# A change to a kernel

A Trainium2 kernel in raw Bass. Each change is traced through the code before it is run; then its result is given, and at the end why.

## The inputs

From the reference program:

~~~python
kernel_name = 'mk_flamingo_gated_d2_seqx_r8_c5c51d'
~~~

The reference program's inputs, by name, type and shape:

~~~text
x: float32 [128, 64, 128]
ctx_1024: float32 [128, 64, 128]
mask_1x1xSxS2_ik0: int32 [1, 1, 64, 64]
g_xattn: float32 [2]
g_ffn: float32 [2]
L0_xattn_Wq: float32 [128, 128]
L0_xattn_bq: float32 [128]
L0_xattn_Wk: float32 [128, 128]
L0_xattn_bk: float32 [128]
L0_xattn_Wv: float32 [128, 128]
L0_xattn_bv: float32 [128]
L0_xattn_Wo: float32 [128, 128]
L0_xattn_bo: float32 [128]
L0_ffn_gate_w: float32 [128, 4]
L0_ffn_gate_b: float32 [4]
L0_ffn_dp_w1: float32 [128, 64]
L0_ffn_dp_b1: float32 [64]
L0_ffn_dp_w2: float32 [64, 1]
L0_ffn_dp_b2: float32 [1]
L0_ffn_ew1: float32 [4, 128, 256]
L0_ffn_eb1: float32 [4, 256]
L0_ffn_ew2: float32 [4, 256, 128]
L0_ffn_eb2: float32 [4, 128]
L1_xattn_Wq: float32 [128, 128]
L1_xattn_bq: float32 [128]
L1_xattn_Wk: float32 [128, 128]
L1_xattn_bk: float32 [128]
L1_xattn_Wv: float32 [128, 128]
L1_xattn_bv: float32 [128]
L1_xattn_Wo: float32 [128, 128]
L1_xattn_bo: float32 [128]
L1_ffn_w1: float32 [512, 128]
L1_ffn_conv_w: float32 [512, 1, 3]
L1_ffn_conv_b: float32 [512]
L1_ffn_w2: float32 [128, 512]
~~~

## The kernel

This version passes the check below. Parts that the changes do not touch are left out, as marked.

~~~python
import math
import concourse.bass as bass
from concourse import mybir
from contextlib import ExitStack
F32 = mybir.dt.float32
BF16 = mybir.dt.bfloat16
F32R = mybir.dt.float32r
I32 = mybir.dt.int32
ALU = mybir.AluOpType
ACT = mybir.ActivationFunctionType
AX = mybir.AxisListType
P = 128
B, S, D = 128, 64, 128
H, HD = 16, 8
BT = P // S
T = B // BT
NPAIR = H // 2
JH, RQ = 4, 4
E, HE = 4, 256
EC = E * HE // P
DPH = 64
G = 4
NG = T // G
GW = E + DPH
F = 512
FC = F // P
TAPS = 3
VW = HD + 1
LN_EPS = 1e-5
Q_EPS = 1e-5
SCALE = 1.0 / math.sqrt(HD)
NEG = 1e30
ROUND = 1.5 * 2.0 ** 23
C_ID, C_ONE, C_J, C_R, C_H, C_TIE, C_THR, C_POW, C_RND, C_EPS, C_NEG = \
    0, 128, 256, 260, 264, 266, 282, 285, 286, 287, 288
C_ALL = 289
def build(nc, a, out):
    with ExitStack() as ctx:
        def sb(name, shape, dt=F32):
            return ctx.enter_context(nc.sbuf_tensor(name, shape, dt))
        def sem(name):
            return ctx.enter_context(nc.semaphore(name))
        bank = [ctx.enter_context(nc.psum_tensor(f"bank{i}", [P, 512], F32)) for i in range(8)]
# ... lines 44 to 136 left out
        sc_l = sb("sc_l", [P, 1])
# ... lines 138 to 148 left out
        names = """const_in attn_w_in moe_w_in ffn_w_in g_in mask_in
# ... lines 150 to 156 left out
            eb_mult eb_v eb_added y_mm y_v
            x_max h_max sc_v sc_ready sc_late sc_set q1_done xq_ready xq_tr xhi_copied xlo_done xlo_copied conv_mm hpre_done silu_done q2_ready
            q2_tr q2_copied out_mm x_out""".split()
        s = {n: sem(n) for n in names}
        x_in = [sem(f"x_in{i}") for i in range(2)]
        ctx_ld = [sem(f"ctx_ld{i}") for i in range(2)]
        stored = sem("stored")
        def wait(eng, name, value):
            if isinstance(value, int) and value <= 0:
                return
            eng.wait_ge(s[name], value)
        def lead_in(step, first, last, T=T):
            for t in range(first, last + 1):
                step(t, t % 2, lambda k: 0 <= t + k < T)
        def run_tiles(eng, step, lead, lag, lo=2, T=T, first=None, before=(), body=2):
            before = dict(before)
            n = (T - lead - lo) // body
            def straight(first, end):
                for t in range(first, end):
                    if t in before:
                        before[t]()
                    step(t, t % 2, lambda k: 0 <= t + k < T)
            straight(-lead if first is None else first, lo)
            if lo in before:
                before[lo]()
# ... lines 182 to 186 left out
        def x_tile(t):
            return x_all[:, bass.ds(t * D, D)]
        def ln_stats(dve, f, t, par):
            n = LN0[f] + t
            if f == 0:
                dve.wait_ge(x_in[par], (t + (2 - par)) * 8)
            else:
                wait(dve, {2: "y_v", 3: "x_attn"}[f], {2: E * (t + 1), 3: T + t + 1}[f])
            wait(dve, "ln_mv", n - 1)
            dve.bn_stats(ln_st[:, par, :], x_tile(t)).then_inc(s["ln"], 1)
        def ln_mean_ready(dve, f, t):
            n = LN0[f] + t
            wait(dve, "ln_ready", LN_STEPS * (n - 1))
            wait(dve, "ln", n + 1)
        def ln_mean(dve, par):
            dve.bn_aggr(ln_mv[:, par, :], ln_st[:, par, :]).then_inc(s["ln_mv"], 1)
        LN_STEPS = 4
        def ln_rstd(pool, f, t, par):
            n = LN0[f] + t
            m = LN_STEPS * n
            def step(out, a, b, op):
                pool.tensor_tensor(out, a, b, op).then_inc(s["ln_ready"], 1)
            wait(pool, "ln_mv", n + 1)
            wait(pool, "xn_ready", n - 1)
            step(ln_ve[:, par, :], ln_mv[:, par, 1:2], const[:, C_EPS:C_EPS + 1], ALU.add)
            step(ln_nm[:, par, :], ln_mv[:, par, 0:1], const[:, C_NEG:C_NEG + 1], ALU.mult)
            pool.wait_ge(s["ln_ready"], m + 2)
            step(ln_rs[:, par, :], ln_ve[:, par, :], const[:, C_POW:C_POW + 1], ALU.pow)
            pool.wait_ge(s["ln_ready"], m + 3)
            step(ln_nr[:, par, :], ln_nm[:, par, :], ln_rs[:, par, :], ALU.mult)
        def ln_apply(act, f, t, par, free, free_at):
            n = LN0[f] + t
            wait(act, "ln_ready", LN_STEPS * (n + 1))
            wait(act, free, free_at)
            act.activation(xn[:, par, :], x_tile(t), ACT.Identity, bias=ln_nr[:, par, :],
                           scale=ln_rs[:, par, :]).then_inc(s["xn_ready"], 1)
        TERN_DVE = 4
        GATE_STEPS = 16
        block = ctx.enter_context(nc.Block())
        @block.sync
        def _(sp):
            def load(dst, src, name):
                sp.dma_start(dst, src).then_inc(s[name], 16)
            def col(v):
                return v.rearrange("(p o) -> p o", o=1)
            def attention_weights(L):
                for n, w in enumerate("qkvo"):
                    load(w_raw[:, L, n, :], a[f"L{L}_xattn_W{w}"], "attn_w_in")
                for n, w in enumerate("qkv"):
                    load(b_col[:, L, n:n + 1], col(a[f"L{L}_xattn_b{w}"]), "attn_w_in")
                load(bo_row[:, L, :], a[f"L{L}_xattn_bo"].partition_broadcast(P), "attn_w_in")
# ... lines 238 to 243 left out
            def load_ctx(L, t, par):
                wait(sp, "xc_tr", L * T + t - 1)
                sp.dma_start(ctx_in[:, par, :], c_d[bass.ds(t * P, P), :]).then_inc(ctx_ld[par], 16)
            def attention0(t, par, has):
                if has(3):
                    if not isinstance(t, int) or t + 3 >= 2:
                        wait(sp, "ln", t + 2)
                    sp.dma_start(x_all[:, bass.ds((t + 3) * D, D)], x_d[bass.ds((t + 3) * P, P), :])\
                        .then_inc(x_in[1 - par], 16)
                if has(1):
                    load_ctx(0, t + 1, 1 - par)
# ... lines 255 to 276 left out
            def attention1(t, par, has):
                if has(1):
                    load_ctx(1, t + 1, 1 - par)
            run_tiles(sp, attention1, 1, 0)
            def store(t, par, has):
                wait(sp, "x_out", t + 1)
                sp.dma_start(o_d[bass.ds(t * P, P), :], x_tile(t)).then_inc(stored, 16)
            run_tiles(sp, store, 0, 0)
            sp.wait_ge(stored, 16 * T)
        MOE_LOADS = 10
        @block.gpsimd
        def _(pool):
            pool.memset(x_lo[:], 0.0).then_inc(s["zero_set"], 1)
            pool.wait_ge(s["const_in"], 16)
            def attention(L):
                def step(t, par, has):
                    if has(3):
                        ln_rstd(pool, 2 * L, t + 3, 1 - par)
                    if has(1):
                        n = L * T + t + 1
                        wait(pool, "xn_ready", L * T + t + 2)
                        pool.tensor_tensor(x_tile(t + 1), x_tile(t + 1), bo_row[:, L, :], ALU.add)\
                            .then_inc(s["bo_added"], 1)
                return step
            pool.wait_ge(s["setup_v"], 1)
            def experts(u, par, has):
                def add_biases(k, j):
                    t = G * (u + k) + j
                    wait(pool, "eb_mult", E * (t + 1))
                    wait(pool, "eb_added", t)
                    pool.tensor_tensor(eb_acc[:, :, :], eb_t[:, j % 2, 0:2, :], eb_t[:, j % 2, 2:4, :], ALU.add)\
                        .then_inc(s["eb_v"], 1)
                    pool.wait_ge(s["eb_v"], 2 * t + 1)
                    pool.tensor_tensor(eb_sum[:], eb_acc[:, 0, :], eb_acc[:, 1, :], ALU.add)\
                        .then_inc(s["eb_v"], 1)
                    pool.wait_ge(s["eb_v"], 2 * t + 2)
                    pool.tensor_tensor(x_tile(t), x_tile(t), eb_sum[:], ALU.add).then_inc(s["eb_added"], 1)
                if has(0):
                    add_biases(0, 2)
                    add_biases(0, 3)
                if has(1):
                    add_biases(1, 0)
                    add_biases(1, 1)
                if has(3):
                    m = 4 * (u + 3)
                    def step(out, a, b, op):
                        pool.tensor_tensor(out, a, b, op).then_inc(s["m_ready"], 1)
                    def all_tiles(c):
                        return const[:, c:c + 1].to_broadcast([P, G])
                    wait(pool, "m_mean", G * (u + 4))
                    wait(pool, "m_xn_ready", G * (u + 2))
                    step(m_ve[:, 1 - par, :], m_mv[:, 1 - par, :, 1], all_tiles(C_EPS), ALU.add)
                    step(m_nm[:, 1 - par, :], m_mv[:, 1 - par, :, 0], all_tiles(C_NEG), ALU.mult)
                    pool.wait_ge(s["m_ready"], m + 2)
                    step(m_rs[:, 1 - par, :], m_ve[:, 1 - par, :], all_tiles(C_POW), ALU.pow)
                    pool.wait_ge(s["m_ready"], m + 3)
                    step(m_nr[:, 1 - par, :], m_nm[:, 1 - par, :], m_rs[:, 1 - par, :], ALU.mult)
            attention1 = attention(1)
            w1_flat = f_w1[:].rearrange("p c d -> p (c d)")
            def ternary(w, i):
                k = TERN_DVE + 3 * i
                pool.wait_ge(s["tern"], k)
                pool.tensor_scalar(w, w, f_s[:, 4 + i:5 + i], ROUND, ALU.mult, ALU.add).then_inc(s["tern"], 1)
                pool.wait_ge(s["tern"], k + 1)
                pool.tensor_scalar(w, w, -ROUND, 1.0, ALU.add, ALU.min).then_inc(s["tern"], 1)
                pool.wait_ge(s["tern"], k + 2)
                pool.tensor_scalar(w, w, -1.0, 0.0, ALU.max, ALU.add).then_inc(s["tern"], 1)
            def tap_weights(tap):
                pool.wait_ge(s["tern"], TERN_DVE + 3)
                for c in range(FC):
                    pool.tensor_scalar(f_tap[:, tap, c, :], f_w1[:, c, :], f_cw[:, c, tap:tap + 1], 0.0,
                                       ALU.mult, ALU.add).then_inc(s["tap_ready"], 1)
            run_tiles(pool, attention(0), 3, 0, body=4, before={T - 2: lambda: lead_in(experts, -3, -2, NG)})
            run_tiles(pool, experts, 3, 0, T=NG, first=-1, before={
                NG - 3: lambda: ternary(w1_flat, 0),
                NG - 2: lambda: (lead_in(attention1, -3, -2), ternary(f_w2[:], 1)),
                NG - 1: lambda: (pool.wait_ge(s["setup_v"], 3), lead_in(attention1, -1, -1), tap_weights(0))})
            run_tiles(pool, attention1, 3, 0, first=0, body=4, before={
                0: lambda: tap_weights(1), 1: lambda: tap_weights(2)})
            def ffn(t, par, has):
                o = 1 - par
                if has(4):
                    ln_rstd(pool, 3, t + 4, par)
                if has(2):
                    wait(pool, "q1_done", t + 3)
                    wait(pool, "xq_tr", t + 1)
                if has(-2):
                    wait(pool, "sc_ready", t + 3)
                    wait(pool, "q2_tr", t - 3)
                if has(1):
                    wait(pool, "xhi_copied", t + 2)
                    wait(pool, "xlo_copied", t + 1)
                    pool.tensor_tensor(x_lo[:], x_t[:, o, :], tap_hi[:, o, 1, :, :].rearrange("p b s -> p (b s)"),
                                       ALU.subtract).then_inc(s["xlo_done"], 1)
                if has(2):
                    pool.tensor_scalar(xdq[:, par, :], q1[:], -ROUND, sc_i[:, o, 0:1], ALU.add, ALU.mult)\
                        .then_inc(s["xq_ready"], 1)
                if has(-2):
                    pool.tensor_scalar(q2[:, par, :], hact[:, par, :], sc_q[:, o, 1:2], ROUND, ALU.mult, ALU.add)\
                        .then_inc(s["q2_ready"], 1)
            run_tiles(pool, ffn, 4, 2, lo=4, body=4)
        @block.scalar
        def _(act):
            act.wait_ge(s["g_in"], 32)
            act.activation(tg[:], graw[:], ACT.Tanh).then_inc(s["tanh_done"], 1)
            act.wait_ge(s["tanh_done"], 1)
            def copy_weights(L):
                act.wait_ge(s["w_tr"], L + 1)
                act.activation(w_t[:, L, 0:3, :], bank[5 * L][:, 0:3 * P], ACT.Copy).then_inc(s["w_copied"], 1)
                act.activation(w_t[:, L, 3, :], bank[5 * L][:, 3 * P:], ACT.Copy, scale=tg[:, L:L + 1])\
                    .then_inc(s["w_copied"], 1)
            copy_weights(0)
            def attention(L):
                def step(t, par, has):
                    n = L * T + t
                    o = 1 - par
                    if has(1):
                        wait(act, "xc_tr", n + 2)
                        wait(act, "qkv_mm", n)
                        act.activation(xct[:, o, :, :, :, :].rearrange("p a b c k -> p (a b) c k"),
                                       bank[4][:, 0:2 * P].rearrange("p (a k) -> p a k", k=S).unsqueeze(2)
                                       .to_broadcast([P, 2 * BT, 2, S]), ACT.Copy).then_inc(s["xc_copied"], 1)
                    if has(-2):
                        wait(act, "o_tr", n - 1)
                        wait(act, "wo_mm", n - 2)
                        act.activation(o_t[:], bank[7][:, 0:P], ACT.Identity, bias=b_col[:, L, 2:3])\
                            .then_inc(s["o_copied"], 1)
                    if has(-1):
                        for half in range(2):
                            wait(act, "p_tr", 2 * (n - 1) + half + 1)
                            wait(act, "pv_mm", n - 1)
                            act.activation(prob_t[:, 4 * half:4 * half + 4, :], bank[2 + half][:], ACT.Copy)\
                                .then_inc(s["p_copied"], 1)
                    if has(0):
                        for half in range(2):
                            wait(act, "sub_done", 2 * n + half + 1)
                            v = prob[:, par, half * 512:(half + 1) * 512]
                            act.activation(v, v, ACT.Exp, scale=SCALE).then_inc(s["exp_done"], 1)
                    if has(2):
                        ln_apply(act, 2 * L, t + 2, par, "xc_tr", n + 1)
                return step
            def bias_products(u, par, k, j):
                t = G * (u + k) + j
                wait(act, "eb_v", 2 * (t - 2) + 1)
                for e in range(E):
                    act.activation(eb_t[:, j % 2, e, :], eb2[:, e * P:(e + 1) * P], ACT.Copy,
                                   scale=gwt[:, 1 - par if k else par, j, e:e + 1]).then_inc(s["eb_mult"], 1)
            def experts_hidden(u, par, has):
                o = 1 - par
                def relu(c):
                    wait(act, "hid_mm", EC * u + c + 1)
                    if c == 0:
                        wait(act, "y_mm", G * u)
                    act.activation(hid[:, c, :], bank[c % 4][:], ACT.Relu, bias=eb1[:, c:c + 1])\
                        .then_inc(s["relu_a"], 1)
                if has(0):
                    relu(0)
                    relu(2)
                if has(1):
                    wait(act, "mx_tr", u + 2)
                    wait(act, "gate_mm", u + 1)
                    act.activation(mxt[:], bank[4][:], ACT.Copy).then_inc(s["mx_copied"], 1)
                    wait(act, "hid_mm", EC * u)
                    act.activation(mx_hi[:, o, :], bank[4][:], ACT.Copy).then_inc(s["mx_hi_done"], 1)
                if has(0):
                    relu(4)
                    relu(6)
            def experts_gate(u, par, has):
                if has(0):
                    bias_products(u, par, 0, 2)
                    bias_products(u, par, 0, 3)
                if has(1):
                    wait(act, "gate_v", GATE_STEPS * (u + 1) + 6)
                    act.activation(ge[:], gls[:], ACT.Exp).then_inc(s["exp_gate"], 1)
                if has(2):
                    wait(act, "m_ready", 4 * (u + 3))
                    wait(act, "mx_tr", u + 2)
                    for j in range(G):
                        act.activation(m_xn[:, j, :], x_tile(G * (u + 2) + j), ACT.Identity,
                                       bias=m_nr[:, par, j:j + 1], scale=m_rs[:, par, j:j + 1])\
                            .then_inc(s["m_xn_ready"], 1)
                if has(1):
                    wait(act, "gate_done", u + 2)
                    bias_products(u, par, 1, 0)
                    bias_products(u, par, 1, 1)
            def experts(u, par, has):
                experts_hidden(u, par, has)
                experts_gate(u, par, has)
            def experts_start():
                act.wait_ge(s["moe_w_in"], 16 * MOE_LOADS)
                act.activation(ew1_hi[:].rearrange("p c h -> p (c h)"), ew1[:].rearrange("p e h -> p (e h)"), ACT.Copy)\
                    .then_inc(s["ew1_split"], 1)
                lead_in(experts, -2, -2, NG)
            attention1 = attention(1)
            run_tiles(act, attention(0), 3, 2, body=4, before={
                T - 1: experts_start,
                T: lambda: (copy_weights(1), lead_in(experts_hidden, -1, -1, NG)),
                T + 1: lambda: lead_in(experts_gate, -1, -1, NG)})
            run_tiles(act, experts, 2, 0, T=NG, first=0, before={
                NG - 2: lambda: lead_in(attention1, -3, -2), NG - 1: lambda: lead_in(attention1, -1, -1)})
            def ffn(t, par, has):
                o = 1 - par
                if has(-1):
                    wait(act, "hpre_done", t)
                    wait(act, "h_max", t - 2)
                    wait(act, "q2_ready", t - 2)
                    act.activation(hact[:, o, :], hpre[:, o, :], ACT.Silu).then_inc(s["silu_done"], 1)
                if has(2):
                    wait(act, "sc_ready", t + 3)
                    wait(act, "xq_ready", t + 2)
                    act.activation(q1[:], xn[:, par, :], ACT.Identity, scale=sc_q[:, o, 0:1],
                                   bias=const[:, C_RND:C_RND + 1]).then_inc(s["q1_done"], 1)
                if has(4):
                    wait(act, "q1_done", t + 3)
                    ln_apply(act, 3, t + 4, par, "x_max", t + 3)
                if has(1):
                    wait(act, "xlo_done", t + 2)
                    wait(act, "conv_mm", t)
                    shifted(tap_lo[:, o], x_lo[:], "xlo_copied")
                if has(2):
                    wait(act, "xq_tr", t + 3)
                    wait(act, "xlo_done", t + 1)
                    act.activation(x_t[:, par, :], bank[4][:, 0:P], ACT.Copy)
                    wait(act, "conv_mm", t + 1)
                    shifted(tap_hi[:, par], bank[4][:, 0:P], "xhi_copied")
            def shifted(dst, src, name):
                src = src.rearrange("p (b s) -> p b s", b=BT)
                act.activation(dst[:, 0, :, 1:S], src[:, :, 0:S - 1], ACT.Copy)
                act.activation(dst[:, 1, :, :], src, ACT.Copy)
                act.activation(dst[:, 2, :, 0:S - 1], src[:, :, 1:S], ACT.Copy).then_inc(s[name], 1)
            def ffn_start():
                act.wait_ge(s["xc_tr"], 2 * T)
                act.wait_ge(s["zero_set"], 1)
                for tap in (tap_hi, tap_lo):
                    for par in range(2):
                        act.activation(tap[:, par, 0, :, 0], x_lo[:, 0:BT], ACT.Copy)
                        act.activation(tap[:, par, 2, :, S - 1], x_lo[:, 0:BT], ACT.Copy).then_inc(s["edges_set"], 1)
                lead_in(ffn, -5, -3)
            def copy_ffn_weights():
                for k in range(TAPS):
                    act.wait_ge(s["tap_tr"], k + 1)
                    act.activation(f_wk_hi[:, k, :], bank[k][:], ACT.Copy).then_inc(s["tap_copied"], 1)
                act.wait_ge(s["tap_tr"], TAPS + 1)
                act.activation(f_w2t[:].rearrange("p c d -> p (c d)"), bank[3][:], ACT.Copy)\
                    .then_inc(s["w2t_copied"], 1)
                lead_in(ffn, -1, -1)
            run_tiles(act, attention1, 3, 2, first=0, body=4, before={
                T - 1: ffn_start, T: lambda: lead_in(ffn, -2, -2), T + 1: copy_ffn_weights})
            run_tiles(act, ffn, 5, 1, lo=4, first=0, body=4)
        @block.vector
        def _(dve):
            dve.wait_ge(s["const_in"], 16)
            dve.tensor_copy(ident16[:], ident).then_inc(s["ident16_done"], 1)
            for par in range(2):
                for b in range(BT):
                    dve.tensor_copy(vb[:, par, :, b, :, HD:VW],
                                    const[:, C_H:C_H + 2].unsqueeze(1).unsqueeze(3).to_broadcast([P, NPAIR, 2, 1]))\
                        .then_inc(s["ones_set"], 1)
            dve.wait_ge(s["attn_w_in"], 16 * 8)
            dve.wait_ge(s["tanh_done"], 1)
            def scale_bo(L):
                dve.tensor_scalar(bo_row[:, L, :], bo_row[:, L, :], tg[:, L:L + 1], None, ALU.mult)\
                    .then_inc(s["setup_v"], 1)
            scale_bo(0)
            dve.tensor_copy(q_mask[:, 0, :, :], const[:, C_R:C_R + RQ].unsqueeze(2).to_broadcast([P, RQ, P]))\
                .then_inc(s["setup_v"], 1)
            dve.wait_ge(s["setup_v"], 2)
            def masks():
                dve.wait_ge(s["attn_w_in"], 16 * 16)
                scale_bo(1)
                dve.wait_ge(s["mask_in"], 32)
                dve.tensor_scalar(m_keep[:], m_int[:], 0.0, None, ALU.not_equal).then_inc(s["mask_v"], 1)
                dve.wait_ge(s["mask_v"], 1)
                dve.tensor_reduce(m_any[:], m_keep[:], AX.X, ALU.max).then_inc(s["mask_v"], 1)
                dve.wait_ge(s["mask_v"], 2)
                dve.tensor_scalar(m_dead[:], m_any[:], -1.0, 1.0, ALU.mult, ALU.add).then_inc(s["mask_v"], 1)
                dve.tensor_scalar(m_diag[:], const[0:S, C_ID:C_ID + S], m_any[0:S, :], None, ALU.mult)\
                    .then_inc(s["mask_v"], 1)
                dve.wait_ge(s["mask_v"], 4)
                dve.tensor_scalar(m_keep2[:], m_keep[:], m_dead[:], 1.0, ALU.max, ALU.subtract).then_inc(s["mask_v"], 1)
                dve.wait_ge(s["mask_v"], 5)
                dve.tensor_scalar(neg_mask[:], m_keep2[:], NEG, None, ALU.mult).then_inc(s["mask_v"], 1)
            def query_masks():
                dve.wait_ge(s["alive_mm"], 1)
                for r in range(RQ):
                    dve.tensor_scalar(q_mask[:, 1, r, :].rearrange("p (b s) -> p b s", b=BT),
                                      bank[4][:, 0:S].unsqueeze(1).to_broadcast([P, BT, S]),
                                      const[:, C_R + r:C_R + r + 1], None, ALU.mult).then_inc(s["setup_v"], 1)
# ... lines 565 to 629 left out
            def experts(u, par, has):
# ... lines 631 to 633 left out
                def gate(k, ins):
                    ins.then_inc(s["gate_v"], 1)
                def after(k):
                    dve.wait_ge(s["gate_v"], m0 + k)
                def relu(c):
                    wait(dve, "hid_mm", EC * u + c + 1)
                    if c == 1:
                        wait(dve, "y_mm", G * u)
                    dve.tensor_scalar(hid[:, c, :], bank[c % 4][:], eb1[:, c:c + 1], 0.0, ALU.add, ALU.max)\
                        .then_inc(s["relu_v"], 1)
                def combine(j, e):
                    t = G * u + j
                    src = x_tile(t) if e == 0 else y_acc[:, (e - 1) % 2, :]
                    dst = x_tile(t) if e == E - 1 else y_acc[:, e % 2, :]
                    if e == 0:
                        wait(dve, "y_mm", t + 1)
                        wait(dve, "eb_added", t + 1)
                    wait(dve, "y_v", E * t + e)
                    dve.scalar_tensor_tensor(out=dst, in0=bank[6 + j % 2][:, e * P:(e + 1) * P],
                                             scalar=gwt[:, par, j, e:e + 1], in1=src, op0=ALU.mult, op1=ALU.add)\
                        .then_inc(s["y_v"], 1)
                def per_tile(v, n):
                    return v[:].unsqueeze(2).to_broadcast([P, G, n])
# ... lines 657 to 743 left out
                        combine(2, e)
                if has(3):
                    wait(dve, "m_ready", 4 * (u + 2))
                    wait(dve, "m_ln", G * (u + 4))
                if has(0):
                    combine(3, 0)
                if has(3):
                    for j in range(G):
                        dve.bn_aggr(m_mv[:, o, j, :], m_st[:, o, j, :]).then_inc(s["m_mean"], 1)
                if has(0):
                    for e in range(1, E):
                        combine(3, e)
            def experts_start():
                masks()
                dve.wait_ge(s["moe_w_in"], 16 * MOE_LOADS)
                dve.tensor_scalar(thr[:], const[:, C_THR:C_THR + E - 1], dp_b2[:], None, ALU.subtract)\
                    .then_inc(s["thr_done"], 1)
                lead_in(experts, -3, -2, NG)
            def tern(ins):
                ins.then_inc(s["tern"], 1)
            def weight_sums():
                dve.wait_ge(s["ffn_w_in"], 64)
                dve.tensor_reduce(f_s[:, 0:1], f_w1[:].rearrange("p c d -> p (c d)"), AX.X, ALU.add,
                                  apply_absolute_value=True).then_inc(s["ffn_sum"], 1)
                dve.tensor_reduce(f_s[:, 1:2], f_w2[:], AX.X, ALU.add, apply_absolute_value=True)\
                    .then_inc(s["ffn_sum"], 1)
            def weight_scales():
                query_masks()
                dve.wait_ge(s["sum_mm"], 1)
                tern(dve.tensor_scalar(f_s[:, 2:4], bank[4][:, S:S + 2], 1.0 / (F * D), Q_EPS, ALU.mult, ALU.max))
                dve.wait_ge(s["ew1_split"], 1)
                dve.tensor_tensor(ew1_lo[:].rearrange("p c h -> p (c h)"), ew1[:].rearrange("p e h -> p (e h)"),
                                  ew1_hi[:].rearrange("p c h -> p (c h)"), ALU.subtract).then_inc(s["ew1_split"], 1)
            def experts_lead():
                dve.wait_ge(s["thr_done"], 1)
                lead_in(experts, -1, -1, NG)
            def ffn_scales():
                dve.wait_ge(s["tern"], 1)
                tern(dve.reciprocal(f_s[:, 4:6], f_s[:, 2:4]))
                tern(dve.tensor_scalar(f_cw[:], f_cw[:], f_s[:, 2:3], None, ALU.mult))
                tern(dve.tensor_scalar(f_s[:, 6:7], f_s[:, 3:4], tg[:, 3:4], 1.0 / 127.0, ALU.mult, ALU.mult))
                dve.wait_ge(s["tern"], TERN_DVE)
                dve.tensor_scalar(sc_f[:, 0:1], ones[:, 0:1], 1.0 / 127.0, None, ALU.mult).then_inc(s["sc_set"], 1)
                dve.tensor_scalar(sc_f[:, 1:2], f_s[:, 6:7], 1.0, None, ALU.mult).then_inc(s["sc_set"], 1)
                dve.tensor_scalar(sc_m[:], ones[:, 0:2], 1.0, None, ALU.mult).then_inc(s["sc_set"], 1)
            attention1 = attention(1)
            run_tiles(dve, attention(0), 3, 2, lo=4, body=4, before={
                T - 3: experts_start, T - 2: weight_sums, T - 1: weight_scales, T + 1: experts_lead})
            run_tiles(dve, experts, 3, 0, T=NG, first=0, before={
                NG - 4: ffn_scales,
                NG - 2: lambda: lead_in(attention1, -3, -2),
                NG - 1: lambda: (dve.wait_ge(s["setup_v"], 7), lead_in(attention1, -1, -1))})
            def ffn(t, par, has):
                o = 1 - par
                scales = has(3) or has(-1)
                if has(-3):
                    wait(dve, "q2_tr", t - 2)
                    wait(dve, "out_mm", t - 4)
                    dve.tensor_scalar(q2t[:, o, :], bank[5][:], ROUND, 127.0, ALU.subtract, ALU.min)\
                        .then_inc(s["q2_copied"], 1)
                if has(-4):
                    wait(dve, "out_mm", t - 3)
                    wait(dve, "sc_late", t - 3)
                    dve.scalar_tensor_tensor(out=x_tile(t - 4), in0=bank[6][:, 0:P], scalar=sc_l[:],
                                             in1=x_tile(t - 4), op0=ALU.mult, op1=ALU.add).then_inc(s["x_out"], 1)
                if has(5):
                    ln_stats(dve, 3, t + 5, o)
                if has(3):
                    wait(dve, "xn_ready", 2 * T + t + 4)
                    wait(dve, "sc_v", 2 * (t + 3))
                    dve.tensor_reduce(sc_m[:, 0:1], xn[:, o, :], AX.X, ALU.max, apply_absolute_value=True)\
                        .then_inc(s["x_max"], 1)
                if has(-1):
                    wait(dve, "silu_done", t)
                    dve.tensor_reduce(sc_m[:, 1:2], hact[:, o, :], AX.X, ALU.max, apply_absolute_value=True)\
                        .then_inc(s["h_max"], 1)
                if has(0):
                    wait(dve, "conv_mm", t + 1)
                    wait(dve, "silu_done", t - 1)
                    dve.tensor_tensor(hpre[:, par, :], bank[par][:], f_cb[:], ALU.add).then_inc(s["hpre_done"], 1)
                if scales:
                    if has(5):
                        ln_mean_ready(dve, 3, t + 5)
                    if has(3):
                        wait(dve, "x_max", t + 4)
                    if has(-1):
                        wait(dve, "h_max", t)
                    wait(dve, "sc_ready", t + 3)
                    dve.tensor_scalar(sc_c[:], sc_m[:], Q_EPS, None, ALU.max).then_inc(s["sc_v"], 1)
                if has(5):
                    if not scales:
                        ln_mean_ready(dve, 3, t + 5)
                    ln_mean(dve, o)
                if has(-3):
                    wait(dve, "x_out", t - 3)
                    dve.tensor_scalar(sc_l[:], sc_i[:, par, 1:2], 1.0, None, ALU.mult).then_inc(s["sc_late"], 1)
                if scales:
                    dve.wait_ge(s["sc_v"], 2 * (t + 3) + 1)
                    dve.reciprocal(sc_r[:], sc_c[:]).then_inc(s["sc_v"], 1)
                    if has(1):
                        wait(dve, "xq_ready", t + 2)
                    if has(-3):
                        wait(dve, "sc_late", t - 2)
                    dve.tensor_tensor(sc_i[:, par, :], sc_c[:], sc_f[:], ALU.mult)
                if scales:
                    dve.wait_ge(s["sc_v"], 2 * (t + 3) + 2)
                    if has(1):
                        wait(dve, "q1_done", t + 2)
                    if has(-3):
                        wait(dve, "q2_ready", t - 2)
                    dve.tensor_scalar(sc_q[:, par, :], sc_r[:], 127.0, None, ALU.mult).then_inc(s["sc_ready"], 1)
            def ffn_start():
                dve.wait_ge(s["sc_set"], 3)
                lead_in(ffn, -5, -4)
            def ffn_weights_lower():
                for k in range(TAPS):
                    dve.wait_ge(s["tap_copied"], k + 1)
                    dve.tensor_tensor(f_wk_lo[:, k, :], bank[k][:], f_wk_hi[:, k, :], ALU.subtract)\
                        .then_inc(s["tap_split"], 1)
                lead_in(ffn, -1, -1)
            run_tiles(dve, attention1, 3, 2, lo=4, first=0, body=4, before={
                T - 2: ffn_start, T - 1: lambda: lead_in(ffn, -3, -3), T: lambda: lead_in(ffn, -2, -2),
                T + 1: ffn_weights_lower})
            run_tiles(dve, ffn, 5, 4, lo=4, first=0, body=4)
        @block.tensor
        def _(pe):
            def tr(dst, src):
                return pe.transpose(dst, src, ident)
            pe.wait_ge(s["const_in"], 16)
            def transpose_weights(L):
                pe.wait_ge(s["attn_w_in"], 16 * 8 * (L + 1))
                for n in range(4):
                    last = tr(bank[5 * L][:, n * P:(n + 1) * P], w_raw[:, L, n, :])
                last.then_inc(s["w_tr"], 1)
            transpose_weights(0)
            pe.wait_ge(s["w_copied"], 2)
            pe.wait_ge(s["ident16_done"], 1)
            pe.wait_ge(s["ones_set"], 4)
            def attention(L):
                def step(t, par, has):
                    n = L * T + t
                    o = 1 - par
                    if has(0):
                        wait(pe, "qk_ready", 2 * n + 2)
                        for half in range(2):
                            wait(pe, "sub_done", 2 * n + half - 1)
                            if L == 1:
                                pe.matmul(bank[half][:].rearrange("p (h k) -> p h k", k=S), ident16[:],
                                          neg_mask[:].unsqueeze(1).to_broadcast([P, 8, S]),
                                          start=True, stop=False, skip_group_check=True)
                            for rr in range(2):
                                r = half * 2 + rr
                                for b in range(BT):
                                    q = slice(b * S, (b + 1) * S)
                                    last = pe.matmul(bank[half][q, rr * 256:(rr + 1) * 256], qq[:, par, r, q],
                                                     kj[:, par, :, q], start=(L == 0), stop=True,
                                                     skip_group_check=True)
                            last.then_inc(s["scores_mm"], 1)
                    if has(1):
                        wait(pe, "xn_ready", L * T + t + 2)
                        wait(pe, "xc_copied", n + 1)
                        tr(bank[4][:, 0:P], xn[:, o, :])
                        pe.wait_ge(ctx_ld[o], L * T * 8 + (t + 1 + 1 + par) * 8)
                        tr(bank[4][:, P:2 * P], ctx_in[:, o, :]).then_inc(s["xc_tr"], 1)
                    if has(-2):
                        wait(pe, "o_norm", 2 * (n - 1))
                        wait(pe, "x_attn", n - 2)
# ... lines 911 to 945 left out
            def experts(u, par, has):
                o = 1 - par
                def hidden(c):
                    k = EC * u + c - 4
                    if c == 0:
                        wait(pe, "mx_hi_done", u + 1)
                        wait(pe, "mx_lo_done", u + 1)
                    wait(pe, "relu_a" if c % 2 == 0 else "relu_v", EC // 2 * u + (c - 4) // 2 + 1)
                    hi, lo = mx_hi[:, par, :], mx_lo[:, par, :]
                    pe.matmul(bank[c % 4][:], ew1_hi[:, c, :], hi, start=True, stop=False)
                    pe.matmul(bank[c % 4][:], ew1_hi[:, c, :], lo, start=False, stop=False)
                    pe.matmul(bank[c % 4][:], ew1_lo[:, c, :], hi, start=False, stop=True).then_inc(s["hid_mm"], 1)
# ... lines 958 to 964 left out
                    for j in range(G):
                        last = tr(bank[4][:, j * P:(j + 1) * P], m_xn[:, j, :])
                    last.then_inc(s["mx_tr"], 1)
                if has(0):
                    for c in range(4, EC):
                        hidden(c)
                if has(1):
                    wait(pe, "mx_copied", u + 2)
                    wait(pe, "gate_v", GATE_STEPS * u + 1)
                    for j in range(G):
                        last = pe.matmul(bank[5][:, j * GW:(j + 1) * GW], mxt[:, j * P:(j + 1) * P], gate_w[:],
                                         start=True, stop=True)
                    last.then_inc(s["gate_mm"], 1)
                if has(0):
                    wait(pe, "relu_a", EC // 2 * (u + 1))
                    wait(pe, "relu_v", EC // 2 * (u + 1))
                    for j in range(G):
                        wait(pe, "y_v", E * (G * u + j - 1))
                        for e in range(E):
                            for c in range(2):
                                last = pe.matmul(bank[6 + j % 2][:, e * P:(e + 1) * P],
                                                 hid[:, 2 * e + c, j * P:(j + 1) * P], ew2[:, 2 * e + c, :],
                                                 start=(c == 0), stop=(c == 1))
                        last.then_inc(s["y_mm"], 1)
            def layer1_queries():
                pe.wait_ge(s["xc_copied"], T)
                pe.wait_ge(s["mask_v"], 4)
                pe.matmul(bank[4][:, 0:S], ones[0:S, :], m_diag[:], start=True, stop=True).then_inc(s["alive_mm"], 1)
                pe.wait_ge(s["setup_v"], 7)
                pe.wait_ge(s["ffn_sum"], 2)
                pe.matmul(bank[4][:, S:S + 2], ones, f_s[:, 0:2], start=True, stop=True).then_inc(s["sum_mm"], 1)
            def experts_lead():
                pe.wait_ge(s["v_ready"], 2 * T)
                pe.wait_ge(s["qk_ready"], 2 * T)
                transpose_weights(1)
                pe.wait_ge(s["tern"], 1)
                pe.wait_ge(s["w_copied"], 4)
                lead_in(experts, -1, -1, NG)
            def attention1_lead():
                pe.wait_ge(s["w_copied"], 4)
                pe.wait_ge(s["mx_copied"], NG)
                pe.wait_ge(s["mx_hi_done"], NG)
                pe.wait_ge(s["mx_lo_done"], NG)
                pe.wait_ge(s["gate_v"], GATE_STEPS * (NG - 1) + 1)
                lead_in(attention1, -1, -1)
            attention1 = attention(1)
            run_tiles(pe, attention(0), 3, 2, body=4, before={T - 1: layer1_queries, T: experts_lead})
            pe.wait_ge(s["x_attn"], T)
            pe.wait_ge(s["w_copied"], 4)
            pe.wait_ge(s["tern"], 1)
            pe.wait_ge(s["ew1_split"], 2)
            run_tiles(pe, experts, 2, 0, T=NG, first=0, before={NG - 1: attention1_lead})
            pe.wait_ge(s["y_v"], E * T)
            pe.wait_ge(s["mask_v"], 6)
            def ffn(t, par, has):
                o = 1 - par
                if has(0):
                    wait(pe, "xhi_copied", t + 1)
                    wait(pe, "xlo_copied", t + 1)
                    wait(pe, "hpre_done", t - 1)
                    for tap in range(TAPS):
                        hi = tap_hi[:, par, tap, :, :].rearrange("p b s -> p (b s)")
                        lo = tap_lo[:, par, tap, :, :].rearrange("p b s -> p (b s)")
                        pe.matmul(bank[par][:], hi, f_wk_hi[:, tap, :], start=(tap == 0), stop=False)
                        pe.matmul(bank[par][:], hi, f_wk_lo[:, tap, :], start=False, stop=False)
                        last = pe.matmul(bank[par][:], lo, f_wk_hi[:, tap, :], start=False, stop=(tap == TAPS - 1))
                    last.then_inc(s["conv_mm"], 1)
                if has(-3):
                    wait(pe, "q2_copied", t - 2)
                    wait(pe, "x_out", t - 3)
                    for c in range(FC):
                        last = pe.matmul(bank[6][:, 0:P], q2t[:, o, c * P:(c + 1) * P], f_w2t[:, c, :],
                                         start=(c == 0), stop=(c == FC - 1))
                    last.then_inc(s["out_mm"], 1)
                if has(2):
                    wait(pe, "xq_ready", t + 3)
                    wait(pe, "xhi_copied", t + 2)
                    tr(bank[4][:, 0:P], xdq[:, par, :]).then_inc(s["xq_tr"], 1)
                if has(-2):
                    wait(pe, "q2_ready", t - 1)
                    wait(pe, "q2_copied", t - 2)
                    for c in range(FC):
                        last = tr(bank[5][:, c * P:(c + 1) * P], q2[:, par, c * P:(c + 1) * P])
                    last.then_inc(s["q2_tr"], 1)
            def ffn_weights():
                pe.wait_ge(s["sub_done"], 4 * T)
                pe.wait_ge(s["p_copied"], 4 * T)
                for tap in range(TAPS):
                    pe.wait_ge(s["tap_ready"], FC * (tap + 1))
                    for c in range(FC):
                        last = tr(bank[tap][:, c * P:(c + 1) * P], f_tap[:, tap, c, :])
                    last.then_inc(s["tap_tr"], 1)
                for c in range(FC):
                    last = tr(bank[3][:, c * P:(c + 1) * P], f_w2[:, c * P:(c + 1) * P])
                last.then_inc(s["tap_tr"], 1)
                lead_in(ffn, -1, -1)
            def ffn_lead():
                pe.wait_ge(s["xc_copied"], 2 * T)
                lead_in(ffn, -2, -2)
            run_tiles(pe, attention1, 3, 2, first=0, body=4, before={T: ffn_lead, T + 1: ffn_weights})
            pe.wait_ge(s["x_attn"], 2 * T)
            pe.wait_ge(s["tap_copied"], TAPS)
            pe.wait_ge(s["tap_split"], TAPS)
            pe.wait_ge(s["edges_set"], 4)
            pe.wait_ge(s["w2t_copied"], 1)
            run_tiles(pe, ffn, 5, 4, lo=4, first=0, body=4)
def constants(np):
    c = np.zeros((P, C_ALL), np.float32)
    p = np.arange(P)
    c[:, C_ID:C_ID + P] = np.eye(P)
    c[:, C_ONE:C_ONE + P] = 1
    for j in range(JH):
        c[:, C_J + j] = (p // HD) % JH == j
    for r in range(RQ):
        c[:, C_R + r] = p // (JH * HD) == r
    for h in range(2):
        c[:, C_H + h] = p // S == h
    for e in range(E):
        for f in range(E):
            c[:, C_TIE + e * E + f] = f < e
    for i, v in enumerate((0.75, 1.25, 1.75)):
        z = np.float32(math.log(math.expm1(v)))
        c[:, C_THR + i] = np.nextafter(z, np.float32(2)) if i == 1 else z
    c[:, C_POW] = -0.5
    c[:, C_RND] = ROUND
    c[:, C_EPS] = LN_EPS
    c[:, C_NEG] = -1
    return c
_INS = ['x', 'ctx_1024', 'mask_1x1xSxS2_ik0', 'g_xattn', 'g_ffn'] + [
    f"L{L}_xattn_{w}{c}" for L in range(2) for c in "qkvo" for w in "Wb"] + [
    f"L0_ffn_{n}" for n in ("gate_w", "gate_b", "dp_w1", "dp_b1", "dp_w2", "dp_b2", "ew1", "eb1", "ew2", "eb2")] + [
    f"L1_ffn_{n}" for n in ("w1", "conv_w", "conv_b", "w2")]
def kernel(**inputs):
    import numpy as np
    import concourse.bacc as bacc
    from concourse.bass_utils import run_bass_kernel_spmd
    nc = bacc.Bacc("TRN2", target_bir_lowering=False, num_devices=1)
    arrays, aps = {}, {}
    for name in _INS:
        v = np.ascontiguousarray(inputs[name])
        arrays[f"in_{name}"] = v
        aps[name] = nc.dram_tensor(f"in_{name}", v.shape, mybir.dt.from_np(v.dtype), kind="ExternalInput").ap()
    arrays["in_const"] = constants(np)
    aps["const"] = nc.dram_tensor("in_const", (P, C_ALL), F32, kind="ExternalInput").ap()
    out = nc.dram_tensor("out_x", (B, S, D), F32, kind="ExternalOutput").ap()
# ... lines 1110 to 1113 left out
~~~

## The check

Each version is built for the chip and then run in the instruction-level simulator with its race detector on. The run must end, and the outputs must be finite and agree with the reference within bounds. A version can fail by a data race, a semaphore race, a deadlock, NaN or inf, wrong values, a read of memory that it has not written, or a refusal by the build. The simulator fills memory that was never written with NaN and refuses most reads of bytes that still belong to an earlier tile.

## Change 1, to the kernel above

~~~diff
--- before.py
+++ after.py
@@ -359,13 +359,14 @@
                     ln_rstd(pool, 3, t + 4, par)
                 if has(2):
                     wait(pool, "q1_done", t + 3)
-                    wait(pool, "xq_tr", t + 1)
-                if has(-2):
-                    wait(pool, "sc_ready", t + 3)
-                    wait(pool, "q2_tr", t - 3)
-                if has(1):
-                    wait(pool, "xhi_copied", t + 2)
-                    wait(pool, "xlo_copied", t + 1)
+                else:
+                    if has(-2):
+                        wait(pool, "sc_ready", t + 3)
+                        wait(pool, "q2_tr", t - 3)
+                    if has(1):
+                        wait(pool, "xhi_copied", t + 2)
+                        wait(pool, "xlo_copied", t + 1)
+                if has(1):
                     pool.tensor_tensor(x_lo[:], x_t[:, o, :], tap_hi[:, o, 1, :, :].rearrange("p b s -> p (b s)"),
                                        ALU.subtract).then_inc(s["xlo_done"], 1)
                 if has(2):
@@ -478,7 +479,6 @@
                 o = 1 - par
                 if has(-1):
                     wait(act, "hpre_done", t)
-                    wait(act, "h_max", t - 2)
                     wait(act, "q2_ready", t - 2)
                     act.activation(hact[:, o, :], hpre[:, o, :], ACT.Silu).then_inc(s["silu_done"], 1)
                 if has(2):
@@ -487,17 +487,15 @@
                     act.activation(q1[:], xn[:, par, :], ACT.Identity, scale=sc_q[:, o, 0:1],
                                    bias=const[:, C_RND:C_RND + 1]).then_inc(s["q1_done"], 1)
                 if has(4):
-                    wait(act, "q1_done", t + 3)
-                    ln_apply(act, 3, t + 4, par, "x_max", t + 3)
+                    ln_apply(act, 3, t + 4, par, "q1_done", t + 3)
                 if has(1):
                     wait(act, "xlo_done", t + 2)
-                    wait(act, "conv_mm", t)
+                    if not has(2):
+                        wait(act, "conv_mm", t)
                     shifted(tap_lo[:, o], x_lo[:], "xlo_copied")
                 if has(2):
                     wait(act, "xq_tr", t + 3)
-                    wait(act, "xlo_done", t + 1)
                     act.activation(x_t[:, par, :], bank[4][:, 0:P], ACT.Copy)
-                    wait(act, "conv_mm", t + 1)
                     shifted(tap_hi[:, par], bank[4][:, 0:P], "xhi_copied")
             def shifted(dst, src, name):
                 src = src.rearrange("p (b s) -> p b s", b=BT)
@@ -798,12 +796,11 @@
                 scales = has(3) or has(-1)
                 if has(-3):
                     wait(dve, "q2_tr", t - 2)
-                    wait(dve, "out_mm", t - 4)
                     dve.tensor_scalar(q2t[:, o, :], bank[5][:], ROUND, 127.0, ALU.subtract, ALU.min)\
                         .then_inc(s["q2_copied"], 1)
                 if has(-4):
-                    wait(dve, "out_mm", t - 3)
-                    wait(dve, "sc_late", t - 3)
+                    if not has(-3):
+                        wait(dve, "out_mm", t - 3)
                     dve.scalar_tensor_tensor(out=x_tile(t - 4), in0=bank[6][:, 0:P], scalar=sc_l[:],
                                              in1=x_tile(t - 4), op0=ALU.mult, op1=ALU.add).then_inc(s["x_out"], 1)
                 if has(5):
@@ -824,11 +821,10 @@
                 if scales:
                     if has(5):
                         ln_mean_ready(dve, 3, t + 5)
-                    if has(3):
-                        wait(dve, "x_max", t + 4)
                     if has(-1):
                         wait(dve, "h_max", t)
-                    wait(dve, "sc_ready", t + 3)
+                    else:
+                        wait(dve, "x_max", t + 4)
                     dve.tensor_scalar(sc_c[:], sc_m[:], Q_EPS, None, ALU.max).then_inc(s["sc_v"], 1)
                 if has(5):
                     if not scales:
@@ -847,10 +843,8 @@
                     dve.tensor_tensor(sc_i[:, par, :], sc_c[:], sc_f[:], ALU.mult)
                 if scales:
                     dve.wait_ge(s["sc_v"], 2 * (t + 3) + 2)
-                    if has(1):
+                    if not has(-1) and has(1):
                         wait(dve, "q1_done", t + 2)
-                    if has(-3):
-                        wait(dve, "q2_ready", t - 2)
                     dve.tensor_scalar(sc_q[:, par, :], sc_r[:], 127.0, None, ALU.mult).then_inc(s["sc_ready"], 1)
             def ffn_start():
                 dve.wait_ge(s["sc_set"], 3)
@@ -1019,7 +1013,6 @@
             def ffn(t, par, has):
                 o = 1 - par
                 if has(0):
-                    wait(pe, "xhi_copied", t + 1)
                     wait(pe, "xlo_copied", t + 1)
                     wait(pe, "hpre_done", t - 1)
                     for tap in range(TAPS):
@@ -1038,11 +1031,11 @@
                     last.then_inc(s["out_mm"], 1)
                 if has(2):
                     wait(pe, "xq_ready", t + 3)
-                    wait(pe, "xhi_copied", t + 2)
                     tr(bank[4][:, 0:P], xdq[:, par, :]).then_inc(s["xq_tr"], 1)
                 if has(-2):
                     wait(pe, "q2_ready", t - 1)
-                    wait(pe, "q2_copied", t - 2)
+                    if not has(-3):
+                        wait(pe, "q2_copied", t - 2)
                     for c in range(FC):
                         last = tr(bank[5][:, c * P:(c + 1) * P], q2[:, par, c * P:(c + 1) * P])
                     last.then_inc(s["q2_tr"], 1)
~~~

### Trace

1. Hunks in order. T = B // BT = 64, so ffn runs to step 67 on DVE.
 - Pool ffn: `q1_done` t+3 alone is waited when has(2). The waits on `xq_tr`, `sc_ready`, `q2_tr`, `xhi_copied` and `xlo_copied` go there. Buffers: x_lo, xdq, q2.
 - ACT Silu: `h_max` t-2 goes (hact).
 - ACT ln_apply: `x_max` gives way to `q1_done` (xn).
 - ACT shifted: `conv_mm` t is kept only without has(2); `xlo_done` t+1 and `conv_mm` t+1 go (tap_lo, x_t, tap_hi).
 - DVE q2t: `out_mm` t-4 goes. DVE x_out: `out_mm` t-3 is kept only without has(-3), and `sc_late` t-3 goes (q2t, bank 6, sc_l).
 - DVE scales: one of `h_max`/`x_max`; `sc_ready` goes; sc_q loses `q1_done` when has(-1), and `q2_ready`.
 - PE: two `xhi_copied` waits go; `q2_copied` is kept only without has(-3) (bank 4, bank 5, taps).

2. Does Pool's `q1_done` t+3 cover x_lo for tile t+1? ACT raises it at step t. At step t-1 ACT already issued `shifted(tap_lo...)` (xlo_copied t+1) and `shifted(tap_hi...)` (xhi_copied t+2). The Trainium skill calls the ACT queue strict FIFO, and `shifted` itself increments only on its third copy, so the later increment covers the earlier copies. At t=10, q1_done 13 follows xhi_copied 12 and xlo_copied 11. Covered.

3. Does it cover xdq and q2? ACT step t-1 waited `xq_tr` t+2, above the former t+1. PE raised q2_tr t-3 at its step t-2, before that transpose, and the skill states that matmuls complete in program order. The q1 instruction also waited `sc_ready` t+3, so sc_i and sc_q are there. From t=62 has(2) is false and the old waits return through the `else`. Closed.

4. May Silu at step t overwrite hact[o], last used by tile t-3? `q2_ready` t-2 comes from Pool step t-1, behind q1_done t+2 or an explicit sc_ready t+2. DVE step t-2 raised sc_ready t+2 after h_max t-2. So `h_max` was implied.

5. Is xn[par] free for tile t+4? Its readers are q1 for tile t+2 (q1_done t+3) and the max reduction (x_max t+3). That q1 waited sc_ready t+3, which DVE raises in step t-1 after x_max t+3. At t=-4 and t=-3 both old and new targets are zero or less. Both readers are ordered.

6. tap_lo[o] for tile t+1 needs conv_mm t. With t of 1 or more, Silu in the same ACT step waited `hpre_done` t, and DVE reached that only after conv_mm t. tap_hi[par] for tile t+2 needs conv_mm t+1: `xq_tr` t+3 is raised in PE step t after that step's convolution. The x_t and tap_hi reads by Pool at tile t are covered by the kept `xlo_done` t+2. These hold.

7. PE side. `xlo_copied` t+1 comes from ACT step t-1, and xhi for tile t from step t-2, so the taps are ready. The bank 4 transpose waits `xq_ready` t+3; Pool issued that behind q1_done t+3, hence after xhi_copied t+2, so the ACT read of bank 4 is over. For bank 5, with has(-3) the out matmul in the same step already waited `q2_copied` t-2. No bank conflict appears here.

8. DVE scales. `h_max` t is raised in this step, after x_max t+4 and after the previous step's sc_i and sc_q, so by in-order completion it covers the reads of sc_c and sc_r. At t=-3..0 the `else` uses x_max t+4, which does the same. For sc_q, `silu_done` t implies ACT step t-1's q1_done t+2, and Silu waited q2_ready t-2. With t of 3 or more, scales needs t up to 64, where has(-1) holds. Nothing is lost.

9. DVE q2t and bank 6. `q2_tr` t-2 is raised at PE step t-1, after that step's out matmul (out_mm t-3). This covers both the q2t[o] reuse (out_mm t-4) and the bank 6 read. At t=67 has(-3) is false and `out_mm` 64 is waited explicitly. Ordered.

10. What replaces `sc_late` t-3 before `scalar=sc_l[:]`? sc_l is written by DVE at step t-1 with `dve.tensor_scalar(sc_l[:], ...).then_inc(s["sc_late"], 1)`, bringing the count to t-3. In a middle trip, step t-1 then enters `if scales:` and runs `wait(dve, "sc_late", t - 2)`, which with t-1 is the value t-3. At t=20, step 19 waits sc_late 17. Closed, as long as step t-1 has scales.

11. Does step t-1 have scales at the end? `scales = has(3) or has(-1)` holds up to t=64. The read at t=65 is covered by step 64 (sc_late 62). At step 65, has(3) asks for tile 68 and has(-1) for tile 64: both are false. sc_l is still written there (has(-3), tile 62, sc_late 63), and no wait on it follows.

12. Step 66 waits `q2_tr` 64, writes q2t, then reads sc_l for tile 62. Can q2_tr 64 imply sc_late 63? PE raised it at step 65 after q2_copied 63, x_out 62 and q2_ready 64. DVE writes sc_l at step 65 after x_out 62, so none of those follows the write. Not implied; only another DVE instruction stands between.

13. Step 67 is barer. Step 66 waits x_out 63, writes sc_l (sc_late 64) and ends. Step 67 waits `out_mm` 64, then its `scalar_tensor_tensor` reads sc_l for tile 63. PE's out matmul at step 66 waits q2_copied 64 and x_out 63, both raised before the sc_l write. So out_mm 64 does not imply sc_late 64, and the write and read are consecutive DVE instructions with no order.

14. Is one DVE queue enough for that pair? The Trainium skill says the drain does not make a same-engine read-after-write safe, and a [P,1] value used as the next op's per-partition scalar is read stale without a semaphore. That is this form exactly. The surrounding code also waits on DVE's own semaphores for such reads, as before `dve.reciprocal(sc_r[:], sc_c[:])`. The tail of run_tiles is left out, but `run_tiles(dve, ffn, 5, 4, ...)` passes a lag of 4, and every tile needs its x_out, so steps 66 and 67 run.

15. Weighing: the removed waits are implied elsewhere, except `sc_late` in the last two steps, whose replacement lived in a block guarded by scales. The missing order is independent of schedule. A race report on sc_l is forecast ahead of any wrong value, since in simulated time the write may well land before out_mm 64.

Verdict before the run: it fails with a data race (chance of passing: 8 in 100).

### Result

The version failed with a data race.

~~~text
RaceCondition: Single-core race (core 0)
READ(sc_l) without proper synchronization with prior op WRITE(sc_l) which is DVE instruction #3468, but this READ is only synchronized with DVE instructions through #3467.
Prior Instruction I-5670 : DVE TensorScalarPtr wait:S[x_out]>=62 out=[dt.float32@sc_l_set:[[1, 128], [1, 1]]] in=[dt.float32@sc_i_set+3:[[4, 128], [1, 1]], 1] op0=AluOpType.mult reverse0=False op1=AluOpType.bypass reverse1=False apply_transpose=False is_tensor_scalar_addr=False is_scalar_tensor_tensor=False is_tensor_tensor_scan=False negate_second_output=False  update:S[sc_late]++1
Current Instruction I-5673 : DVE TensorScalarPtr out=[dt.float32@x_all_set+7936:[[8192, 128], [1, 128]]] in=[dt.float32@bank6_set:[[512, 128], [1, 128]], dt.float32@sc_l_set:[[1, 128], [1, 1]], dt.float32@x_all_set+7936:[[8192, 128], [1, 128]]] op0=AluOpType.mult reverse0=False op1=AluOpType.add reverse1=False apply_transpose=False is_tensor_scalar_addr=False is_scalar_tensor_tensor=True is_tensor_tensor_scan=False negate_second_output=False  update:S[x_out]++1
~~~

## Trying a fix

Step 12 found this fault. Offset 7936 is 62 * 128, so I-5673 is the step-66 read for tile 62; I-5670, waiting `x_out` 62, is the step-65 write raising `sc_late` to 63. Step 67 has the same gap with 64. The repair must supply both waits.

~~~diff
--- before.py
+++ after.py
@@ -802,4 +802,6 @@
                     if not has(-3):
                         wait(dve, "out_mm", t - 3)
+                    if not has(-1):
+                        wait(dve, "sc_late", t - 3)
                     dve.scalar_tensor_tensor(out=x_tile(t - 4), in0=bank[6][:, 0:P], scalar=sc_l[:],
                                              in1=x_tile(t - 4), op0=ALU.mult, op1=ALU.add).then_inc(s["x_out"], 1)
~~~

`has(-1)` is false from step 65, so steps 65, 66 and 67 wait `sc_late` 62, 63 and 64. Each value was raised by the preceding step's `sc_l` write, so no deadlock follows. Earlier reads keep the wait inside the scales block. At step 66, `sc_i` is covered by `x_out` 63. A fault hidden in the last two steps remains possible, but bank 6 and `q2t` recount as ordered, so a pass is likely. Chance of passing: 93 in 100.

The patched version passed the check.

The pass confirms that a `sc_late` wait before the `sc_l` read closes the reported race and that no second fault follows; the patched version was not run on a chip. The patch cures the fault at steps 66 and 67. At step 65 it repeats a wait for 62 that step 64 already made, so that one adds no new order. It gives up only a small part of the change, in the drain.

## Why change 1 failed

The deciding rule is in the message and in the Trainium skill's page on the Vector engine: DVE program order alone does not make a same-engine read-after-write safe. Before the change, `wait(dve, "sc_late", t - 3)` directly ahead of the read gave the order in every step, whatever `scales` was.

On a chip, harm is unclear: one intervening DVE op removes the measured stale read, and step 66 has the q2t op. Step 67 has none, though its wait on PE may delay the read (not run).

The trace in hindsight. Steps 11 and 12 decided it, and both hold. Step 13's second pair, at step 67, was not reported, since the run stopped first; by the code it lacks order too, and the patched version closes it with sc_late 64.

Step 14 relied on run_tiles, whose tail is left out, but the message confirms that step 66 ran. The patched version differs from the failing one only in the `sc_late` wait and passed, which settles for the checker the removals closed in steps 2 to 9.

To carry over. When a wait is dropped because a later wait in the previous step implies it, evaluate that other wait's guard for every step in which the write and the read run, the lead-in and the drain steps included. Here it turned false in the drain while both still ran.
